# Masked cross-attention, two RWKV layers, and a perceiver block with MLP

A Trainium2 kernel in Tile, and a series of changes to it. Each change is traced through the code, then its result is given.

The kernel keeps the residual `xn` in SBUF as one tile per batch and 128-row block, and passes it through `layer0`, `recurrent` and `layer3`. `recurrent` cuts the two recurrent layers into 16 units of 256 positions; its generators `mixes`, `outputs` and `channels` yield a group and a phase, and `follow` files them in `steps`, so several units overlap while one loop over groups rises. TensorE writes matmuls and transposes to PSUM tiles of a few slots, ScalarE and VectorE empty them, and GpSimd and accumulating DMAs take part of the elementwise work. Engines named in `tc.manual_schedule` keep the order of the code: four engines in the first two stages, and only PE in `layer3`. Semaphores follow from the tile accesses, and a tile gets its slot at its first write, after the earlier holder's last access.

## The inputs

The reference program's inputs, by name, type and shape:

~~~text
x: float32 [4, 512, 512]
ctx_2048: float32 [4, 512, 512]
mask_Bx1xSxS2_ff0: float32 [4, 1, 512, 512]
mask_BxS2_ik0: int32 [4, 512]
L0_xattn_Wq: float32 [512, 512]
L0_xattn_bq: float32 [512]
L0_xattn_Wk: float32 [512, 128]
L0_xattn_bk: float32 [128]
L0_xattn_Wv: float32 [512, 128]
L0_xattn_bv: float32 [128]
L0_xattn_Wo: float32 [512, 512]
L0_xattn_bo: float32 [512]
L0_xattn_gamma: float32 [512]
L0_xattn_beta: float32 [512]
L1_xattn_ln1_w: float32 [512]
L1_xattn_ln1_b: float32 [512]
L1_xattn_ln2_w: float32 [512]
L1_xattn_ln2_b: float32 [512]
L1_xattn_maa_x: float32 [512]
L1_xattn_maa_w: float32 [512]
L1_xattn_maa_k: float32 [512]
L1_xattn_maa_v: float32 [512]
L1_xattn_maa_r: float32 [512]
L1_xattn_maa_g: float32 [512]
L1_xattn_maa_w1: float32 [512, 160]
L1_xattn_maa_w2: float32 [5, 32, 512]
L1_xattn_time_decay: float32 [512]
L1_xattn_decay_w1: float32 [512, 64]
L1_xattn_decay_w2: float32 [64, 512]
L1_xattn_faaaa: float32 [32, 16, 1]
L1_xattn_Wr: float32 [512, 512]
L1_xattn_Wk: float32 [512, 512]
L1_xattn_Wv: float32 [512, 512]
L1_xattn_Wg: float32 [512, 512]
L1_xattn_Wo: float32 [512, 512]
L1_xattn_gn_w: float32 [512]
L1_xattn_gn_b: float32 [512]
L1_xattn_fmaa_k: float32 [512]
L1_xattn_fmaa_r: float32 [512]
L1_xattn_fWk: float32 [512, 512]
L1_xattn_fWr: float32 [512, 512]
L1_xattn_fWv: float32 [512, 512]
L2_xattn_ln1_w: float32 [512]
L2_xattn_ln1_b: float32 [512]
L2_xattn_ln2_w: float32 [512]
L2_xattn_ln2_b: float32 [512]
L2_xattn_maa_x: float32 [512]
L2_xattn_maa_w1: float32 [512, 160]
L2_xattn_maa_w2: float32 [5, 32, 512]
L2_xattn_maa_stack: float32 [5, 512]
L2_xattn_time_decay: float32 [512]
L2_xattn_decay_w1: float32 [512, 64]
L2_xattn_decay_w2: float32 [64, 512]
L2_xattn_faaaa: float32 [32, 16]
L2_xattn_Wr: float32 [512, 512]
L2_xattn_Wk: float32 [512, 512]
L2_xattn_Wv: float32 [512, 512]
L2_xattn_Wg: float32 [512, 512]
L2_xattn_Wo: float32 [512, 512]
L2_xattn_gn_w: float32 [512]
L2_xattn_gn_b: float32 [512]
L2_xattn_ffn_maa_k: float32 [512]
L2_xattn_ffn_maa_r: float32 [512]
L2_xattn_ffn_Wk: float32 [512, 512]
L2_xattn_ffn_Wr: float32 [512, 512]
L2_xattn_ffn_Wv: float32 [512, 512]
L3_xattn_q_w: float32 [512, 512]
L3_xattn_q_b: float32 [512]
L3_xattn_kv_w: float32 [512, 1024]
L3_xattn_kv_b: float32 [1024]
L3_xattn_out_w: float32 [512, 512]
L3_xattn_out_b: float32 [512]
L3_xattn_postnorm_w: float32 [512]
L3_xattn_mlp_w1: float32 [512, 2048]
L3_xattn_mlp_b1: float32 [2048]
L3_xattn_mlp_w2: float32 [2048, 512]
L3_xattn_mlp_b2: float32 [512]
~~~

## The kernel

This version passes the check below. Parts that the changes do not touch are left out, as marked.

~~~python
from contextlib import ExitStack
import concourse.bass as bass
import concourse.tile as tile
from concourse import mybir
from concourse._compat import with_exitstack
from concourse.masks import make_identity
F32 = mybir.dt.float32
I32 = mybir.dt.int32
AF = mybir.ActivationFunctionType
ALU = mybir.AluOpType
AX = mybir.AxisListType
PSUM = bass.MemoryType.PSUM
P = 128
B, L, C = 4, 512, 512
KC = C // P
LT = L // P
HS = 16
TS = 256
BUFS = {"mix": 4, "cx": 3}
NW = 4
NVEC = 15
(V_MAAX, V_MAA, V_DECAY, V_LN1W, V_LN1B, V_GNW, V_GNB, V_LN2W, V_LN2B, V_FK, V_FR) = (
# ... lines 23 to 25 left out
def tile_xattn_rwkv_perceiver(ctx: ExitStack, tc: tile.TileContext, t: dict, out: bass.AP):
    nc = tc.nc
    const = ctx.enter_context(tc.tile_pool(name="const", bufs=1))
    xpool = ctx.enter_context(tc.tile_pool(name="xres", bufs=1))
    wpool = ctx.enter_context(tc.tile_pool(name="w", bufs=NW))
    ident = const.tile([P, P], F32, name="ident")
    make_identity(nc, ident)
    mhalf = const.tile([P, TS // 4], F32, name="mhalf")
    nc.gpsimd.memset(mhalf, -0.5)
    def group_mask(n, name):
        g = P // n
        m = const.tile([P, n], F32, name=name)
# ... lines 38 to 46 left out
    xn = [[xpool.tile([P, C], F32, name=f"x_{b}_{lt}") for lt in range(LT)] for b in range(B)]
    def load_w(src, name):
        w = wpool.tile([P, KC, C], F32, tag="w", name=name)
        nc.sync.dma_start(w, src.rearrange("(k p) n -> p k n", p=P))
        return w
    def row_bcast(pool, src, n, name):
        r = pool.tile([P, n], F32, name=name)
        nc.sync.dma_start(r, src[None, :].to_broadcast([P, n]))
        return r
    def mm(ps, pairs):
        for i, (lhsT, rhs) in enumerate(pairs):
            nc.tensor.matmul(ps, lhsT, rhs, start=(i == 0), stop=(i == len(pairs) - 1))
    def inv_sqrt(pool, var, n, scale, eps, tag):
        r = pool.tile([P, n], F32, tag=tag, name=tag)
# ... lines 61 to 63 left out
    def layer_norm(pool, tiles, eps, dst):
        n = len(tiles)
        mv = pool.tile([P, n, 2], F32, tag="ln_mv", name="ln_mv")
        for i, x in enumerate(tiles):
            st = pool.tile([P, 6], F32, tag="ln_st", name="ln_st", bufs=2)
# ... lines 69 to 74 left out
    def psum_tile(shape, name):
        pool, tag = psum["p"]
        return pool.tile(shape, F32, tag=tag, name=name)
    def layer0(ahead, ep):
        NG, NKV, HD = 4, 8, 16
        NR = 4
        with (
            tc.tile_pool(name="l0c", bufs=1) as cp,
            tc.tile_pool(name="l0b", bufs=2) as bp,
            tc.tile_pool(name="l0s", bufs=2) as sp,
            tc.tile_pool(name="l0ps", bufs=7, space=PSUM) as ps_s,
            tc.tile_pool(name="l0po", bufs=1, space=PSUM) as ps_o,
        ):
            wk = cp.tile([P, KC, P], F32, name="wk")
            nc.sync.dma_start(wk, t["L0_Wk"].rearrange("(k p) n -> p k n", p=P))
            bk = cp.tile([P, 1], F32, name="bk")
            nc.sync.dma_start(bk, t["L0_bk"][:, None])
            bq = cp.tile([P, NG], F32, name="bq")
# ... lines 93 to 95 left out
            pm2 = cp.tile([P, 2], F32, name="pm2")
            nc.vector.tensor_reduce(pm2, par, AX.X, ALU.add)
            bkm = cp.tile([P, 2], F32, name="bkm")
            nc.vector.tensor_scalar(bkm, pm2, bk, None, ALU.mult)
            one2 = cp.tile([P, 2], F32, name="one2")
# ... lines 101 to 105 left out
            mxs = cp.tile([P, 2, LT, P], F32, name="mxs")
            nc.gpsimd.memset(mxs, 0.0)
            st = {}
            FIRST, PIECE, TURN, SUMS, LAST = range(5)
# ... lines 110 to 114 left out
            def loads(b):
                nonlocal wq, wv, bv
                d = st[b] = {"q": [None] * NG, "nm": [None] * LT, "nmT": [None] * LT, "o2": None}
                cT = d["cT"] = wpool.tile([P, KC, L], F32, tag="w", name="cT")
# ... lines 119 to 122 left out
                xT = d["xT"] = wpool.tile([P, KC, L], F32, tag="w", name="xT")
                nc.sync.dma_start(xT, t["xT"][:, b * L : (b + 1) * L].rearrange("(k p) n -> p k n", p=P))
                if wv is None:
                    wv = cp.tile([P, KC, P], F32, name="wv")
# ... lines 127 to 129 left out
            def mask(b, lt):
                nm = st[b]["nm"][lt] = bp.tile([P, L], F32, tag="nm", name="nm", bufs=5)
# ... lines 132 to 142 left out
            def rows_again(b):
                rows = wpool.tile([P, KC, C], F32, tag="w", name="rows")
# ... lines 145 to 147 left out
                st[b]["o3"] = sp.tile([P, LT, KC, P], F32, tag="aT", name="o3s", bufs=5)
            def keys(b):
                d = st[b]
                km = d["km"] = bp.tile([P, 2, L], F32, tag="km", name="km")
                pk = ps_s.tile([P, L], F32, tag="s", name="pk")
# ... lines 153 to 157 left out
            def vals(b):
                d = st[b]
                vp = d["vp"] = bp.tile([P, LT, NKV, 2 * HD], F32, tag="vp", name="vp")
                nc.gpsimd.memset(vp, 0.0)
                nc.gpsimd.memset(vp[:, :, :, HD : HD + 1], 1.0)
                pv = ps_s.tile([P, LT, NKV, HD], F32, tag="s", name="pv")
# ... lines 164 to 174 left out
            def query(b, g):
                d = st[b]
                q = d["q"][g] = bp.tile([P, L], F32, tag="q", name="q", bufs=3)
                pq = ps_s.tile([P, L], F32, tag="s", name="pq")
                yield from halves(pq, [(wq[:, k, g * P : (g + 1) * P], d["xT"][:, k, :]) for k in range(KC)])
                nc.scalar.activation(q, pq, AF.Identity, bias=bq[:, g : g + 1], scale=0.25)
            def maskT(b, s):
                d = st[b]
                pt = ps_s.tile([P, L], F32, tag="s", name="ptm")
                for lt in range(LT):
                    nc.tensor.transpose(pt[:, lt * P : (lt + 1) * P], d["nm"][lt][:, s * P : (s + 1) * P], ident)
                nmT = d["nmT"][s] = bp.tile([P, L], F32, tag="nmT", name="nmT", bufs=5)
                nc.scalar.copy(nmT, pt)
            def scores(u):
# ... lines 189 to 191 left out
                for r in range(NR):
                    rs = slice(32 * r, 32 * r + 32)
                    psc = ps_s.tile([P, L], F32, tag="s", name="psc")
# ... lines 195 to 203 left out
                for r in range(NR):
                    sc = sp.tile([P, L], F32, tag="sc", name="sc", bufs=1)
# ... lines 206 to 209 left out
            def lowered(u):
                b, g, a, _ = u
                d = st[b]
                pt = ps_s.tile([P, LT, P], F32, tag="s", name="pmx")
                for lt in range(LT):
                    nc.tensor.transpose(pt[:, lt, :], mxs[:, a, lt, :], ident)
                q2 = d["q2", a] = sp.tile([P, L], F32, tag="q2", name="q2")
                nc.vector.tensor_tensor(q2, d["q"][g], pt.rearrange("p l q -> p (l q)"), ALU.subtract)
            def turned(u, s, aT):
                b, g, a, _ = u
                d = st[b]
                w = sp.tile([P, NR, L], F32, tag="aT", name="aT", bufs=5)
                aT.append(w)
                nmT = d["nmT"][s]
                n = NR if u == units[-1] else 1
                for r in range(NR):
                    rs = slice(32 * r, 32 * r + 32)
                    pst = ps_s.tile([P, L], F32, tag="s", name="pst")
                    nc.tensor.matmul(
                        pst,
                        d["km"][rs, a, s * P : (s + 1) * P],
                        d["q2", a][rs, :],
                        start=True,
                        stop=True,
                        tile_position=(32 * r, 0),
                    )
                    if r < n:
                        nc.vector.tensor_tensor(w[:, r, :], pst, nmT, ALU.add)
                    else:
                        nc.scalar.copy(w[:, r, :], pst)
                if n < NR:
                    nc.gpsimd.tensor_tensor(
                        w[:, n:, :], w[:, n:, :], nmT[:, None, :].to_broadcast([P, NR - n, L]), ALU.add
                    )
            def weights(s, aT):
                w = aT[s].rearrange("p r l -> p (r l)")
                nc.scalar.activation(w, w, AF.Exp)
            def values(u, aT, po, s):
                b, g, a, _ = u
                for r in range(NR):
                    nc.tensor.matmul(
                        po[32 * r : 32 * r + 32, :],
                        st[b]["vp"][:, s, 2 * r + a, :],
                        aT[s][:, r, :],
                        start=(s == 0),
                        stop=(s == LT - 1),
                        tile_position=(0, 32 * r),
                    )
            def outputs(u, po):
                b, g, a, _ = u
                d = st[b]
                o1 = sp.tile([P, L], F32, tag="o1", name="o1")
                nc.scalar.copy(o1, po)
                yield 1, PIECE
                pn = ps_s.tile([P, LT, NR, 2 * HD], F32, tag="s", name="pn")
                for lt in range(LT):
                    nc.tensor.transpose(
                        pn[:, lt].rearrange("p r d -> p (r d)"), o1[:, lt * P : (lt + 1) * P], ident
                    )
                yield 0, LAST
                if d["o2"] is None:
                    d["o2"] = [
                        sp.tile([P, NR, 2, NG, HD], F32, tag="o2", name="o2", bufs=2 * LT) for _ in range(LT)
                    ]
                rs = sp.tile([P, LT, NR], F32, tag="rs", name="rs")
                nc.vector.reciprocal(rs, pn[:, :, :, HD])
                for lt in range(LT):
                    nc.vector.tensor_tensor(
                        d["o2"][lt][:, :, a, g, :],
                        pn[:, lt, :, :HD],
                        rs[:, lt, :, None].to_broadcast([P, NR, HD]),
                        ALU.mult,
                    )
            def finish(b, lt):
                x = xn[b][lt]
                bo, gamma, beta = st[b]["rows"]
                final = b + 1 == B
                nc.gpsimd.tensor_tensor(x, x, bo, ALU.add)
                o2 = st[b]["o2"][lt].rearrange("p r a g d -> p (r a g d)")
                pt = ps_s.tile([P, KC, P], F32, tag="s", name="pt2")
                for k in range(KC):
                    nc.tensor.transpose(pt[:, k, :], o2[:, k * P : (k + 1) * P], ident)
                y = st[b]["o3"][:, lt] if final else sp.tile([P, KC, P], F32, tag="o1", name="o3")
                nc.scalar.copy(y, pt)
                yield (1 + lt if final else 2), PIECE
                pp = ps_s.tile([P, C], F32, tag="s", name="pp")
                pairs = [(y[:, k, :], wo[:, k, :]) for k in range(KC)]
                if final:
                    mm(pp, pairs)
                else:
                    yield from halves(pp, pairs)
                yield 0, LAST
                nc.vector.tensor_tensor(x, pp, x, ALU.add)
                if not final:
                    yield 1, LAST
                mv = ep.tile([P, 2, 2], F32, tag="mv_mix", name="ln_mv")[:, 0]
                s6 = ep.tile([P, 6], F32, tag="ln_st", name="ln_st", bufs=4)
                nc.vector.bn_stats(s6, x)
                nc.vector.bn_aggr(mv, s6)
                rstd = inv_sqrt(ep, mv[:, 1:2], 1, 1.0, 1e-6, "rs_mix")
                yield 1, LAST
                nc.vector.tensor_scalar(x, x, mv[:, 0:1], rstd, ALU.subtract, ALU.mult)
                nc.gpsimd.tensor_tensor(x, x, gamma, ALU.mult)
                nc.gpsimd.tensor_tensor(x, x, beta, ALU.add)
            units = [(b, g, a, lt) for b in range(B) for g in range(NG) for a in range(2) for lt in range(LT)]
            NU = len(units) // B
# ... lines 316 to 318 left out
            def spread(i, gen):
                at = next(gen, None)
                if at:
                    later(i + at[0], at[1], spread, i + at[0], gen)
            def piece(i, f, *args):
                later(i, PIECE, lambda: spread(i, f(*args)))
            def values_of(u, aT, s, box):
                if s == 0:
                    box.append(ps_o.tile([P, L], F32, tag="o", name="po"))
                values(u, aT, box[0], s)
# ... lines 329 to 381 left out
    def recurrent(lp, ep):
        NI = 4
        NT = TS // P
        units = [(li, b, hf) for li in (1, 2) for b in range(B) for hf in range(L // TS)]
        orders = {1: "wkvrg", 2: "kwvrg"}
        G = 2 * NI
        TP = TS // 2
        EARLY, SOON, MID, LATE = range(4)
        mp = sp = pvr = pyp = W = A = None
        k32 = group_mask(32, "k32")
        ksel = lp.tile([P, 4, 32], F32, name="ksel")
        nc.vector.tensor_copy(ksel, k32[:, None, :].to_broadcast([P, 4, 32]))
        kself = ksel.rearrange("p a h -> p (a h)")
        g32 = lp.tile([P, 32], F32, name="g32")
        nc.vector.tensor_reduce(g32, ident.rearrange("p (a h) -> p h a", a=4), AX.X, ALU.add)
        gm32 = lp.tile([P, 32], F32, name="gm32")
        nc.vector.tensor_scalar(gm32, g32, 1.0 / HS, None, ALU.mult)
        vsel = lp.tile([P, 32, 4], F32, name="vsel")
        nc.vector.tensor_copy(vsel, g32[:, :, None].to_broadcast([P, 32, 4]))
        vself = vsel.rearrange("p h a -> p (h a)")
        gsel = lp.tile([P, 4, 32], F32, name="gsel")
        nc.vector.tensor_copy(gsel, g32[:, None, :].to_broadcast([P, 4, 32]))
        gself = gsel.rearrange("p a h -> p (a h)")
        gmean = lp.tile([P, P], F32, name="gmean")
        nc.vector.tensor_scalar(gmean, gself, 1.0 / HS, None, ALU.mult)
        rp = lp.tile([P, TS], F32, name="rp")
        nc.gpsimd.memset(rp, 0.0)
        stT = lp.tile([P, KC, B, 2], F32, name="stT")
# ... lines 410 to 412 left out
        def load_small(li):
            n = f"L{li}_"
            d = small[li] = {}
            vec = d["vec"] = lp.tile([P, KC, NVEC], F32, tag="vec", name=n + "vec", bufs=2)
            nc.sync.dma_start(vec, t[n + "vec"].rearrange("(k p) v -> p k v", p=P))
            vk = d["vk"] = lp.tile([P, NI, NVEC], F32, tag="veck", name=n + "veck", bufs=2)
            nc.sync.dma_start(vk, t[n + "vec"].rearrange("(p i) v -> p i v", i=NI))
            u = d["u"] = lp.tile([P, NI], F32, tag="u", name=n + "u", bufs=2)
            nc.sync.dma_start(u, t[n + "u"].rearrange("h (a i) -> (h a) i", i=NI))
            vp = lp.tile([P, NI, NVEC], F32, tag="vecp", name=n + "vecp", bufs=1)
# ... lines 423 to 426 left out
            gn = d["gn"] = lp.tile([P, NI, 2], F32, tag="gnv", name=n + "gn", bufs=2)
            nc.vector.tensor_scalar(gn, vp[:, :, V_GNW : V_GNB + 1], 0.5, None, ALU.mult)
            w1 = d["w1"] = lp.tile([P, KC, 160], F32, tag="w1", name=n + "w1")
            nc.sync.dma_start(w1, t[n + "maa_w1"].rearrange("(k p) n -> p k n", p=P))
            w2 = d["w2"] = lp.tile([P, C], F32, tag="w2", name=n + "w2")
            nc.sync.dma_start(w2, t[n + "maa_w2"][0:4].rearrange("f d c -> (f d) c"))
            dw1 = d["dw1"] = lp.tile([P, KC, 64], F32, tag="dw1", name=n + "dw1")
            nc.sync.dma_start(dw1, t[n + "decay_w1"].rearrange("(k p) n -> p k n", p=P))
            dw2 = d["dw2"] = lp.tile([96, C], F32, tag="dw2", name=n + "dw2")
# ... lines 436 to 438 left out
        yield
        def perm(w, i):
            return w.rearrange("p (m i) -> p i m", i=NI)[:, i]
        def flat(a):
            return a.rearrange("p a l -> p (a l)")
        def pairs(a):
            return a.rearrange("p i (m o) -> p i o m", o=2)
        def firsts(a):
            return a[:, :, :TP]
        def seconds(a):
            return a[:, :, TP:]
        def stats(tag, tiles):
            mv = ep.tile([P, NT, 2], F32, tag="mv_" + tag, name="ln_mv")
            for i, x in enumerate(tiles):
                s6 = ep.tile([P, 6], F32, tag="ln_st", name="ln_st", bufs=4)
                nc.vector.bn_stats(s6, x)
                nc.vector.bn_aggr(mv[:, i, :], s6)
            nm = mv[:, :, 0]
            nc.vector.tensor_scalar(nm, nm, -1.0, None, ALU.mult)
            rstd = inv_sqrt(ep, mv[:, :, 1], NT, 1.0, 1e-5, "rs_" + tag)
            nc.gpsimd.tensor_tensor(nm, nm, rstd, ALU.mult)
            return nm, rstd
        def scaled(tag, tiles, nm, rstd):
            if mp:
                z = mp.tile([P, NT, C], F32, tag=tag, name="z", bufs=BUFS[tag])
            else:
                z = wpool.tile([P, 2, NT, C], F32, tag="w", name="z0")[:, 0]
            for i, x in enumerate(tiles):
                nc.scalar.activation(
                    z[:, i], x, AF.Identity, bias=nm[:, i : i + 1], scale=rstd[:, i : i + 1]
                )
            return z
        def turned(z, vec, xa, wi, bi):
            for k in range(0, KC, 2):
                pt = psum_tile([P, 2, NT, P], "ptn")
                for a in range(2):
                    for i in range(NT):
                        nc.tensor.transpose(pt[:, a, i, :], z[:, i, (k + a) * P : (k + a + 1) * P], ident)
                for a in range(2):
                    nc.scalar.activation(
                        xa[:, k + a],
                        pt[:, a].rearrange("p i l -> p (i l)"),
                        AF.Identity,
                        bias=vec[:, k + a, bi : bi + 1],
                        scale=vec[:, k + a, wi : wi + 1],
                    )
        def added(dst, src):
            nc.gpsimd.dma_start(dst, src, accum_op=ALU.add)
        def shift(sx, cur, before):
            nc.gpsimd.tensor_tensor(sx[:, :, 1:], cur[:, :, : TS - 1], cur[:, :, 1:], ALU.subtract)
            nc.gpsimd.tensor_tensor(sx[:, :, 0], before, cur[:, :, 0], ALU.subtract)
        st = {}
        def mixes(q):
# ... lines 492 to 499 left out
            cur = lp.tile([P, KC, TS], F32, tag="xa", name="xa")
# ... lines 501 to 506 left out
            last = d["last"] = ep.tile([P, KC], F32, tag="last", name="last")
            nc.scalar.copy(last, cur[:, :, TS - 1])
            yield -11 if q == 1 else -9, MID
            if mp:
                sx = mp.tile([P, KC, TS], F32, tag="sx", name="sx", bufs=1)
            else:
                both = wpool.tile([P, 2, KC, TS], F32, tag="w", name="sx0")
# ... lines 514 to 516 left out
            if mp:
                mix = mp.tile([P, KC, TS], F32, tag="mix", name="mixx", bufs=BUFS["mix"])
# ... lines 519 to 523 left out
            th = lp.tile([P, 2, TS], F32, tag="th", name="th")
# ... lines 525 to 539 left out
            def second(pair):
                for x in pair:
                    ms[x] = mp.tile([P, KC, TS], F32, tag="mix", name="mix_" + x, bufs=BUFS["mix"])
                for k in range(0, KC, 2):
                    pms = {x: psum_tile([P, 2, TS], "pmm") for x in pair}
                    for a in range(2):
                        for x in pair:
                            f = order.index(x)
                            r, w = (32 * f, c["w2"]) if f < 4 else (64, c["dw2"])
                            nc.tensor.matmul(
                                pms[x][:, a, :],
                                w[r : r + 32, (k + a) * P : (k + a + 1) * P],
                                th[r : r + 32, f // 4, :],
                                start=True,
                                stop=True,
                                tile_position=(r, 0),
                            )
                    for x in pair:
                        i = V_MAA + order.index(x)
                        for a in range(2):
                            nc.scalar.activation(
                                ms[x][:, k + a, :], pms[x][:, a, :], AF.Identity, bias=vec[:, k + a, i : i + 1]
                            )
            def mixed(pair):
                for x in pair:
                    nc.vector.tensor_tensor(ms[x], ms[x], sx, ALU.mult)
                    if q:
                        added(ms[x], cur)
                    else:
                        nc.vector.tensor_tensor(ms[x], ms[x], cur, ALU.add)
            def product(x):
                dst = d[x] = mp.tile(full, F32, tag="o_" + x, name="o_" + x, bufs=1 if x == "v" else 2)
# ... lines 572 to 604 left out
            def gated():
                for dst, pm in gates:
                    nc.vector.scalar_tensor_tensor(dst, dst, 1.0, pm, ALU.add, ALU.mult)
# ... lines 608 to 610 left out
            second("vr")
            yield -7, LATE
            mixed("wk")
            yield -6, LATE
            if hf == 0:
                S = d["S"] = sp.tile([P, NI, HS], F32, tag="S", name="S")
# ... lines 617 to 619 left out
                )
            pm = psum_tile([P, TS], "pm")
            mm(pm[:64], [(c["dw1"][:, k], ms["w"][:, k, :]) for k in range(KC)])
            td = sp.tile([64, TS], F32, tag="td", name="td", bufs=1)
            nc.scalar.activation(td, pm[:64], AF.Tanh)
            mixed("vr")
            yield -5, EARLY
            w = d["w"] = mp.tile(full, F32, tag="o_w", name="o_w", bufs=1)
            mg = ms["g"] = mp.tile([P, KC, TS], F32, tag="mix", name="mix_g", bufs=BUFS["mix"])
            ig = V_MAA + order.index("g")
            for i in range(0, NI, 2):
                pm, pmg = psum_tile([P, 2, TS], "pm"), psum_tile([P, 2, TS], "pmm")
                for a in range(2):
                    nc.tensor.matmul(
                        pm[:, a, :], perm(c["dw2"][:64], i + a), td, start=True, stop=True, tile_position=(0, 0)
                    )
                    nc.tensor.matmul(
                        pmg[:, a, :],
                        c["dw2"][64:96, (i + a) * P : (i + a + 1) * P],
                        th[64:96, 1, :],
                        start=True,
                        stop=True,
                        tile_position=(64, 0),
                    )
                for a in range(2):
                    nc.scalar.activation(
                        w[:, i + a, :].rearrange("p (o m) -> p o m", o=2),
                        pairs(pm)[:, a],
                        AF.Exp,
                        bias=c["vk"][:, i + a, V_DECAY : V_DECAY + 1],
                    )
                for a in range(2):
                    nc.scalar.activation(mg[:, i + a, :], pmg[:, a, :], AF.Identity, bias=vec[:, i + a, ig : ig + 1])
            nc.scalar.activation(w, w, AF.Exp, scale=-1.0)
            yield -5, MID
            product("k")
            yield -4, MID
            if q > 0:
                product("v")
            else:
                ruk = mp.tile(full, F32, tag="mix", name="ruk", bufs=BUFS["mix"])
                product("r")
            yield -4, LATE
            mixed("g")
            yield -3, MID
            if q > 0:
                ruk = mp.tile(full, F32, tag="mix", name="ruk", bufs=BUFS["mix"])
                product("r")
            else:
                product("v")
                repeated(0, 0)
            yield -2, EARLY
            k, r = d["k"], d["r"]
            nc.gpsimd.tensor_tensor(ruk, ruk, k, ALU.mult)
            rk = mp.tile([P, NI, TP], F32, tag="rk", name="rk", bufs=1)
            nc.vector.tensor_tensor(rk, seconds(r), firsts(k), ALU.mult)
            D = d["D"] = mp.tile([P, NI, TP], F32, tag="D", name="D", bufs=1)
            nc.vector.tensor_tensor(D, firsts(w), seconds(w), ALU.mult)
            nc.vector.tensor_tensor(seconds(r), seconds(r), firsts(w), ALU.mult)
            if q > 0:
                yield -2, MID
                product("g")
            yield -2, LATE
            nc.vector.tensor_tensor(firsts(k), firsts(k), seconds(w), ALU.mult)
            if q > 0:
                gated()
            yield 0, EARLY
            pm = psum_tile([P, TS + TP], "al")
            mm(pm[:, :TS], [(kself, ruk[:, i, :]) for i in range(NI)])
            mm(pm[:, TS:], [(kself, rk[:, i, :]) for i in range(NI)])
            al = sp.tile([P, TS], F32, tag="al", name="al", bufs=1)
            nc.scalar.copy(al, pm[:, :TS])
            yield 0, SOON
            nc.vector.tensor_tensor(
                rk, firsts(d["v"]), pm[:, None, TS:].to_broadcast([P, NI, TP]), ALU.mult
            )
            yield 0, LATE
            y = d["y"] = mp.tile(full, F32, tag="y", name="y")
            nc.gpsimd.tensor_tensor(y, d["v"], al[:, None, :].to_broadcast(full), ALU.mult)
            nc.gpsimd.tensor_tensor(seconds(y), seconds(y), rk, ALU.add)
            if q == 0:
# ... lines 701 to 704 left out
        def repeated(q, e):
            vr = vrs[q, e] = pvr.tile([P, 4, 2, TS], F32, tag="vr", name="vr")
            v = st[q]["v"]
            for a in range(4):
                rs = slice(32 * a, 32 * a + 32)
                nc.tensor.matmul(
                    vr[:, a].rearrange("p f l -> p (f l)"),
                    vself[rs],
                    flat(v[rs, 2 * e : 2 * e + 2, :]),
                    start=True,
                    stop=True,
                    tile_position=(32 * a, 0),
                )
        kvs, ys = {}, {}
        def begun(g):
# ... lines 720 to 723 left out
            kv = kvs[g] = mp.tile([P, 8, TP + 1], F32, tag="kv", name="kv")
# ... lines 725 to 744 left out
        def scan(g):
# ... lines 746 to 751 left out
            for h in range(2):
                y = ys[g, h] = mp.tile([P, 4, 2, TP], F32, tag="ry", name="ry", bufs=4)
# ... lines 754 to 759 left out
        def summed(g):
            q, e, i = place(g)
            d = st[q]
            if i == 0:
                d["py"] = pyp.tile([P, 2, TS], F32, tag="y", name="py")
            for a in range(4):
                nc.tensor.matmul(
# ... lines 767 to 770 left out
                    stop=(i == NI - 1),
                    tile_position=(0, 32 * a),
                )
            del ys[g, 0], ys[g, 1]
# ... lines 775 to 778 left out
        def outputs(q):
            li, b, hf = units[q]
            n = f"L{li}_"
            c, d = small[li], st[q]
            y = d["y"]
            NQ = TS // 4
            full = [P, NI, TS]
            mean = sp.tile([P, TS], F32, tag="mean", name="mean", bufs=1)
            nc.gpsimd.tensor_tensor(mean, y[:, 0, :], y[:, 1, :], ALU.add)
            yield 8, LATE
            for i in range(2, NI):
                nc.gpsimd.tensor_tensor(mean, mean, y[:, i, :], ALU.add)
            yield 9, EARLY
            pm = psum_tile([P, TS], "pmean")
            mm(pm, [(gmean, mean)])
            nc.scalar.copy(mean, pm)
            yield 9, LATE
            nc.vector.tensor_tensor(y, y, mean[:, None, :].to_broadcast(full), ALU.subtract)
            yield 10, EARLY
            sq = mp.tile(full, F32, tag="cx", name="sq", bufs=BUFS["cx"])
            nc.scalar.activation(sq, y, AF.Square)
            yield 10, SOON
            var = psum_tile([P, NQ], "var")
            for i in range(NI):
                for a in range(4):
                    nc.tensor.matmul(
                        var[32 * a : 32 * a + 32],
                        gm32,
# ... lines 807 to 812 left out
            rstd = sp.tile([P, NQ], F32, tag="gn_rs", name="gn_rs")
# ... lines 814 to 823 left out
            bc = sp.tile([P, TS], F32, tag="mean", name="bc", bufs=1)
# ... lines 825 to 828 left out
            yg = mp.tile(full, F32, tag="cx", name="yg", bufs=BUFS["cx"])
# ... lines 830 to 839 left out
            wo = wpool.tile([P, NI, C], F32, tag="w", name=n + "wo")
# ... lines 841 to 845 left out
            for lt in range(NT):
                pm = psum_tile([P, C], "pm")
                mm(pm, [(yg[:, i, lt * P : (lt + 1) * P], wo[:, i, :]) for i in range(NI)])
                pms.append(pm)
            yield 15, LATE
            for lt in range(NT):
                x = xn[b][hf * NT + lt]
                nc.vector.tensor_tensor(x, pms[lt], x, ALU.add)
        def channels(q):
            li, b, hf = units[q]
            n = f"L{li}_"
            vec, d = small[li]["vec"], st[q]
            xs = xn[b][hf * NT : (hf + 1) * NT]
            nm, rstd = stats("cx", xs)
            yield 21, EARLY
            z = scaled("cx", xs, nm, rstd)
            yield 22, EARLY
            cur = mp.tile([P, KC, TS], F32, tag="xc", name="xc", bufs=1)
            turned(z, vec, cur, V_LN2W, V_LN2B)
            last = d["lastc"] = sp.tile([P, KC], F32, tag="lastc", name="lastc")
            nc.scalar.copy(last, cur[:, :, TS - 1])
            yield 22, MID
            sx = mp.tile([P, KC, TS], F32, tag="sxc", name="sxc", bufs=1)
            shift(sx, cur, stT[:, :, b, 0] if hf == 0 else st[q - 1]["lastc"])
            def shifted(name, i):
                dst = mp.tile([P, KC, TS], F32, tag="cx", name=name, bufs=BUFS["cx"])
                for k in range(KC):
                    nc.scalar.activation(dst[:, k], sx[:, k], AF.Copy, scale=vec[:, k, i : i + 1])
                added(dst, cur)
                return dst
            yield 23, EARLY
            xk = shifted("xk", V_FK)
            yield 23, LATE
            xr = shifted("xr", V_FR)
            yield 24, MID
            kk = mp.tile([P, KC, TS], F32, tag="cx", name="kk", bufs=BUFS["cx"])
            fk = load_w(t[n + "fWk"], n + "fk")
# ... lines 883 to 907 left out
            for lt in range(NT):
                nc.vector.scalar_tensor_tensor(rr[:, lt], rr[:, lt], 1.0, pvs[lt], ALU.add, ALU.mult)
            yield 27, LATE
            for lt in range(NT):
                added(xs[lt], rr[:, lt])
# ... lines 913 to 916 left out
        steps = {}
        def follow(q, at, gen):
            g, ph = at
            steps.setdefault((G * q + g, ph), []).append((q, gen))
        follow(0, at, first)
        for q in range(len(units)):
            if q > 0:
                follow(q, (-13 if q == 1 else -11, LATE), mixes(q))
            follow(q, (6, LATE), outputs(q))
            follow(q, (19, LATE), channels(q))
        end = G * len(units)
        with (
            tc.tile_pool(name="rm", bufs=2) as mp,
            tc.tile_pool(name="rs", bufs=2) as sp,
            tc.tile_pool(name="rpv", bufs=1, space=PSUM) as pvr,
            tc.tile_pool(name="rpy", bufs=1, space=PSUM) as pyp,
            tc.tile_pool(name="rpp", bufs=3, space=PSUM) as pp,
        ):
            psum["p"] = pp, "p"
            W = [mp.tile([P, 8, TP + 1], F32, tag=f"W{i}", name=f"W{i}", bufs=1) for i in range(2)]
            A = mp.tile([P, 8, TP + 1], F32, tag="A", name="A", bufs=1)
            for z in (*W, A):
                nc.gpsimd.memset(z[:, :, 0:1], 0.0)
            for g in range(at[0], end + 28):
                if 0 < g <= end:
# ... lines 942 to 955 left out
    def layer3():
        NH, HD, N = 16, 32, 2 * L
        NB = N // P
        NR = 4
        T2 = 2 * P
        with (
            tc.tile_pool(name="l3c", bufs=1) as cp,
            tc.tile_pool(name="l3b", bufs=1) as bp,
            tc.tile_pool(name="l3s", bufs=2) as sp,
            tc.tile_pool(name="l3ps", bufs=7, space=PSUM) as ps_s,
            tc.tile_pool(name="l3po", bufs=1, space=PSUM) as ps_o,
        ):
            cols = cp.tile([P, KC, 3], F32, name="cols3")
# ... lines 969 to 971 left out
            ones = cp.tile([P, 32], F32, name="ones")
            nc.gpsimd.memset(ones, 1.0)
            zeros = cp.tile([P, L], F32, name="zeros")
            nc.gpsimd.memset(zeros, 0.0)
            ob = row_bcast(cp, t["L3_ob"], C, "ob")
            b1 = cp.tile([P, 4 * KC], F32, name="b1")
# ... lines 978 to 980 left out
            def begin(b):
                d = st[b]
                cT = d["cT"] = bp.tile([P, KC, L], F32, tag="cT", name="cT")
                nc.sync.dma_start(cT, t["ctxT"][:, b * L : (b + 1) * L].rearrange("(k p) n -> p k n", p=P))
                mi = sp.tile([P, L], I32, tag="sc", name="mi")
                nc.sync.dma_start(mi, t["mask3"][b : b + 1, :].to_broadcast([P, L]))
                nm = bp.tile([P, L], F32, tag="nm", name="nm", bufs=2)
                nc.vector.tensor_scalar(nm, mi, 0.0, 1e30, ALU.is_equal, ALU.mult)
                d["nm"] = nm, zeros
                mci = bp.tile([P, LT], I32, tag="mci", name="mci", bufs=2)
                nc.sync.dma_start(mci, t["mask3"][b].rearrange("(s p) -> p s", p=P))
                mc = d["mc"] = bp.tile([P, LT], F32, tag="mc", name="mc", bufs=2)
                nc.vector.tensor_scalar(mc, mci, 0.0, -1e30, ALU.is_equal, ALU.mult)
                xT = d["xT"] = bp.tile([P, KC, L], F32, tag="xT", name="xT")
                for k in range(KC):
                    pt = ps_s.tile([P, L], F32, tag="s", name="ptx")
                    for i in range(LT):
                        nc.tensor.transpose(pt[:, i * P : (i + 1) * P], xn[b][i][:, k * P : (k + 1) * P], ident)
                    nc.scalar.copy(xT[:, k, :], pt)
                    if k % 2:
                        yield
            def prep(b, m):
                d = st[b]
                ms = slice(m * P, (m + 1) * P)
                w3 = {}
                for x in "qkv":
                    w3[x] = bp.tile([P, KC, P], F32, tag="w3" + x, name="w3" + x)
                    nc.sync.dma_start(w3[x], t["L3_W" + x][:, ms].rearrange("(k p) n -> p k n", p=P))
                q = d["q", m] = bp.tile([P, L], F32, tag="q", name="q", bufs=3)
                pm = ps_s.tile([P, L], F32, tag="s", name="pq")
                mm(pm, [(w3["q"][:, k, :], d["xT"][:, k, :]) for k in range(KC)])
                nc.scalar.activation(q, pm, AF.Identity, bias=cols[:, m, 0:1], scale=-1.0 / HD)
                yield
                kT = d["k", m] = bp.tile([P, 2, L], F32, tag="kT", name="kT", bufs=3)
                v = d["v", m] = bp.tile([P, NB, P], F32, tag="v", name="v", bufs=3)
                for a, src in enumerate((d["cT"], d["xT"])):
                    pm = ps_s.tile([P, L], F32, tag="s", name="pk")
                    mm(pm, [(w3["k"][:, k, :], src[:, k, :]) for k in range(KC)])
                    nc.scalar.activation(kT[:, a, :], pm, AF.Identity, bias=cols[:, m, 1:2])
                    yield
                    pm = ps_s.tile([P, LT, P], F32, tag="s", name="pv")
                    for j in range(LT):
                        mm(pm[:, j, :], [(src[:, k, j * P : (j + 1) * P], w3["v"][:, k, :]) for k in range(KC)])
                    nc.vector.tensor_tensor(
                        v[:, a * LT : (a + 1) * LT, :],
                        pm,
                        vb[:, None, ms].to_broadcast([P, LT, P]),
                        ALU.add,
                    )
                    yield
            def row_scores(lhsT, rhs, name):
                ps = []
                for r in range(NR):
                    rs = slice(32 * r, 32 * r + 32)
                    psc = ps_s.tile([P, L], F32, tag="s", name=name)
# ... lines 1036 to 1038 left out
            def least(u, lt, a):
                b, m = u
                d = st[b]
                if (lt, a) == (0, 0):
                    d["mx", m] = sp.tile([P, 2, LT, NR], F32, tag="mx", name="mx", bufs=2)
                mx = d["mx", m]
                ps = row_scores(d["q", m][:, lt * P : (lt + 1) * P], d["k", m][:, a, :], "psc")
                for r in range(NR):
                    sc = sp.tile([P, L], F32, tag="sc", name="sc", bufs=2)
# ... lines 1048 to 1057 left out
            def spread(u):
                b, m = u
                d = st[b]
                mb = d["mb"] = sp.tile([P, NR, L], F32, tag="mb", name="mb", bufs=1)
                for r in range(NR):
                    pb = ps_s.tile([P, L], F32, tag="s", name="pb")
                    for lt in range(LT):
                        nc.tensor.transpose(
                            pb[:, lt * P : (lt + 1) * P], d["mx", m][:, 1, lt, r : r + 1].to_broadcast([P, P]), ident
                        )
                    nc.scalar.copy(mb[:, r, :], pb)
            def turned(u, s):
                b, m = u
                d = st[b]
                ps = row_scores(d["k", m][:, s // LT, s % LT * P : (s % LT + 1) * P], d["q", m], "pst")
                w = d["w", s] = sp.tile([P, NR, L], F32, tag="aT", name="aT", bufs=3)
                for r in range(NR):
                    nc.vector.tensor_tensor(w[:, r, :], ps[r], d["mb"][:, r, :], ALU.subtract)
                wf = w.rearrange("p r l -> p (r l)")
                if s < LT:
                    nc.scalar.activation(wf, wf, AF.Exp, bias=d["mc"][:, s : s + 1], scale=-1.0)
                else:
                    nc.scalar.activation(wf, wf, AF.Exp, scale=-1.0)
                if s == 1:
                    acc = d["acc", m] = sp.tile([P, NR, L], F32, tag="acc", name="acc", bufs=1)
                    nc.gpsimd.tensor_tensor(acc, d["w", 0], w, ALU.add)
                elif s > 1:
                    nc.gpsimd.tensor_tensor(d["acc", m], d["acc", m], w, ALU.add)
            def columns(po, lhsT, rhs, **kw):
                for r in range(NR):
                    nc.tensor.matmul(
                        po[32 * r : 32 * r + 32, :], lhsT(r), rhs[:, r, :], tile_position=(0, 32 * r), **kw
                    )
            def values(u, s):
                b, m = u
                d = st[b]
                if s == 0:
                    d["po"] = ps_o.tile([P, L], F32, tag="o", name="po")
                v = d["v", m]
                columns(
                    d["po"], lambda r: v[:, s, 32 * r : 32 * r + 32], d["w", s], start=(s == 0), stop=(s == NB - 1)
                )
                if s == NB - 1:
                    if "y" not in d:
                        d["y"] = bp.tile([P, KC, L], F32, tag="y", name="y")
                    nc.scalar.copy(d["y"][:, m, :], d["po"])
            def counted(u):
                b, m = u
                d = st[b]
                pn = ps_s.tile([P, L], F32, tag="s", name="pn")
                columns(pn, lambda r: ones, d["acc", m], start=True, stop=True)
                rs = d["rs", m] = sp.tile([P, L], F32, tag="sc", name="rs")
                nc.vector.reciprocal(rs, pn)
            def divided(u):
                b, m = u
                d = st[b]
                y = d["y"][:, m, :]
                nc.vector.tensor_tensor(y, y, d["rs", m], ALU.mult)
            def finish(b):
# ... lines 1117 to 1120 left out
                for lt in range(LT):
                    pm = ps_s.tile([P, C], F32, tag="s", name="pout")
                    mm(pm, [(y[:, k, lt * P : (lt + 1) * P], wo[:, k, :]) for k in range(KC)])
                    x = xn[b][lt]
                    ao = sp.tile([P, C], F32, tag="ao", name="ao", bufs=4)
                    nc.vector.tensor_tensor(ao, pm, ob, ALU.add)
                    nc.vector.tensor_tensor(ao, ao, x, ALU.add)
                    sq = sp.tile([P, C], F32, tag="sc", name="sq")
                    ss = sp.tile([P, 1], F32, tag="ss", name="ss")
                    nc.scalar.activation(sq, ao, AF.Square, accum_out=ss)
                    rstd = inv_sqrt(sp, ss, 1, 1.0 / C, 1e-6, "rms")
                    nc.vector.tensor_scalar(ao, ao, rstd, None, ALU.mult)
                    nc.gpsimd.tensor_tensor(x, x, b2, ALU.add)
                    aos.append(ao)
                    yield
                for h in range(L // T2):
                    nT = bp.tile([P, KC, T2], F32, tag="nT", name="nT", bufs=2)
                    for k in range(0, KC, 2):
                        pt = ps_s.tile([P, 2, 2, P], F32, tag="s", name="ptn")
# ... lines 1140 to 1154 left out
                for h in range(L // T2):
                    nT = nTs[h]
                    for j in range(4):
                        m1 = load_w(t["L3_W1"][:, j * C : (j + 1) * C], f"l3_m1_{j}")
                        hT = bp.tile([P, KC, T2], F32, tag="hT", name="hT", bufs=2)
                        for m in range(0, KC, 2):
                            pm = ps_s.tile([P, 2, T2], F32, tag="s", name="ph")
# ... lines 1162 to 1170 left out
                        for i in range(2):
                            lt = 2 * h + i
                            pm = ps_s.tile([P, C], F32, tag="s", name="po2")
                            mm(pm, [(hT[:, k, i * P : (i + 1) * P], m2[:, k, :]) for k in range(KC)])
                            nc.vector.tensor_tensor(xn[b][lt], pm, xn[b][lt], ALU.add)
                            if j == 3:
                                nc.sync.dma_start(out[b, lt * P : (lt + 1) * P, :], xn[b][lt])
                            yield
            def chain(*gens):
                for x in gens:
                    yield from x
            def piece(*gens):
                return any(next(x, NB) is None for x in gens)
            units = [(b, m) for b in range(B) for m in range(KC)]
            NU = NB * len(units)
            def behind(i):
                if i < NU - NB * (KC - 1) + 2:
                    return 38 * ((1 - i) % (NB * KC)) // (NB * KC)
                return sum(0.75 if j < NU - NB else 1.35 if j < NU else 2 for j in range(i + 1, NU + NB))
            LAG = 2
            for _ in chain(begin(0), prep(0, 0)):
                pass
            early = rest = iter(())
            left = 0
            for i in range(NU + NB + LAG):
                n, s = divmod(i, NB)
                u, old = [units[j] if 0 <= j < len(units) else None for j in (n, n - 1)]
                if u and s == 0:
                    for _ in early:
                        pass
                    b, m = u
                    if m + 1 < KC:
                        early = prep(b, m + 1)
                    elif b + 1 < B:
                        early = chain(begin(b + 1), prep(b + 1, 0))
                w, ws = divmod(i - NB - LAG, NB)
                if u and ws == 0 and w and w % KC == 0:
                    for _ in rest:
                        pass
                    rest = finish(w // KC - 1)
                    left = 38
                if u:
                    least(u, s // 2, s % 2)
                if piece(early):
                    pass
                elif piece(rest):
                    left -= 1
                if old:
                    if s == 0:
                        spread(old)
                if ws == NB - 1 and 0 <= w < len(units):
                    counted(units[w])
                if old:
                    turned(old, s)
                if left > min(34, behind(i)) and piece(rest):
                    left -= 1
                if 0 <= w < len(units):
                    values(units[w], ws)
                    if ws == NB - 1:
                        divided(units[w])
            for _ in rest:
                pass
            for _ in finish(B - 1):
                pass
    E = mybir.EngineType
    with (
        tc.manual_schedule(engines={E.PE, E.DVE, E.Activation, E.Pool}),
        tc.tile_pool(name="rl", bufs=1) as lp,
        tc.tile_pool(name="rt", bufs=2) as ep,
    ):
        ahead = recurrent(lp, ep)
        layer0(ahead, ep)
        for _ in ahead:
            pass
    with tc.manual_schedule(engines={E.PE}):
        layer3()
# ... lines 1247 to 1287 left out
def kernel(**inputs):
# ... lines 1289 to 1293 left out
    for name, a in _layout({k: np.asarray(v) for k, v in inputs.items()}).items():
        arrays[f"in_{name}"] = a
        aps[name] = nc.dram_tensor(f"in_{name}", a.shape, mybir.dt.from_np(a.dtype), kind="ExternalInput").ap()
    out = nc.dram_tensor("out", (B, L, C), F32, kind="ExternalOutput").ap()
# ... lines 1298 to 1302 left out
~~~

## The check

Each version is built for the chip and then run in the instruction-level simulator with its race detector on. The run must end, and the outputs must be finite and agree with the reference within bounds. A version can fail by a data race (a PSUM bank conflict among them), a semaphore race, a deadlock, NaN or inf, wrong values, a read of memory that it has not written, or a refusal by the build. The simulator fills memory that was never written with NaN and refuses most reads of bytes that still belong to an earlier tile. Tile gives a tile its slot at its first write; tiles of one tag take their slots in the order in which the code first writes them, while other ready work may be reordered; a deadlock over slots is found when the kernel is built.

## Change 1, to the kernel above

~~~diff
--- before.py
+++ after.py
@@ -648,11 +648,11 @@
                         AF.Exp,
                         bias=c["vk"][:, i + a, V_DECAY : V_DECAY + 1],
                     )
-                for a in range(2):
-                    nc.scalar.activation(mg[:, i + a, :], pmg[:, a, :], AF.Identity, bias=vec[:, i + a, ig : ig + 1])
             nc.scalar.activation(w, w, AF.Exp, scale=-1.0)
             yield -5, MID
             product("k")
+            yield -5, LATE
+            second("g")
             yield -4, MID
             if q > 0:
                 product("v")
@@ -783,14 +783,9 @@
             y = d["y"]
             NQ = TS // 4
             full = [P, NI, TS]
+            pm = psum_tile([P, TS], "pmean")
+            mm(pm, [(gmean, y[:, i, :]) for i in range(NI)])
             mean = sp.tile([P, TS], F32, tag="mean", name="mean", bufs=1)
-            nc.gpsimd.tensor_tensor(mean, y[:, 0, :], y[:, 1, :], ALU.add)
-            yield 8, LATE
-            for i in range(2, NI):
-                nc.gpsimd.tensor_tensor(mean, mean, y[:, i, :], ALU.add)
-            yield 9, EARLY
-            pm = psum_tile([P, TS], "pmean")
-            mm(pm, [(gmean, mean)])
             nc.scalar.copy(mean, pm)
             yield 9, LATE
             nc.vector.tensor_tensor(y, y, mean[:, None, :].to_broadcast(full), ALU.subtract)
@@ -922,7 +917,7 @@
         for q in range(len(units)):
             if q > 0:
                 follow(q, (-13 if q == 1 else -11, LATE), mixes(q))
-            follow(q, (6, LATE), outputs(q))
+            follow(q, (9, EARLY), outputs(q))
             follow(q, (19, LATE), channels(q))
         end = G * len(units)
         with (
~~~

The change fills `ms["g"]` through `second("g")` after `product("k")`, leaves the `pmg` matmuls without a reader, and computes the group mean with four accumulating matmuls in `outputs`, now started at `(9, EARLY)`. Two things are to be checked: whether the unread `pmg` and unwritten `mg` leave the `p` and `mix` slots obtainable, and whether all four slices of `y` are final when the `gmean` matmuls read them.

The first `mg` tile has no write left, and a slot is taken at the first write, so it holds none of the four `mix` slots. `second("g")` rebinds `ms["g"]` and writes slices 0 to 3. `order.index("g")` is 4 in both orders, which selects `th[64:96, 1, :]` and rows 64 to 95 of `c["dw2"]`, the operands of the `pmg` matmuls. Its first write comes after `mm(pm[:64], ...)`, the printed last use of `ms["w"]`, and before `mixed("g")` at `(-4, LATE)`. Each `pmg` tile is one bank, written by two matmuls and read by nothing, so its `p` slot is released once they complete.

The unchanged kernel, given as passing, reads slices 0 and 1 of `y` at `(6, LATE)` and slices 2 and 3 after `yield 8, LATE`. At `(9, EARLY)` all four are therefore final, and the subtraction that overwrites `y` stands after `yield 9, LATE`. `mm` sets `start` for the first slice only, so the other three accumulate and the product equals that of the summed slices. `nc.scalar.copy(mean, pm)` then empties the slot.

Verdict: it passes the check.

Result: the version passed the check.

## Change 2, to the kernel above

~~~diff
--- before.py
+++ after.py
@@ -625,22 +625,10 @@
             mixed("vr")
             yield -5, EARLY
             w = d["w"] = mp.tile(full, F32, tag="o_w", name="o_w", bufs=1)
-            mg = ms["g"] = mp.tile([P, KC, TS], F32, tag="mix", name="mix_g", bufs=BUFS["mix"])
-            ig = V_MAA + order.index("g")
             for i in range(0, NI, 2):
-                pm, pmg = psum_tile([P, 2, TS], "pm"), psum_tile([P, 2, TS], "pmm")
+                pm = psum_tile([P, 2, TS], "pm")
                 for a in range(2):
-                    nc.tensor.matmul(
-                        pm[:, a, :], perm(c["dw2"][:64], i + a), td, start=True, stop=True, tile_position=(0, 0)
-                    )
-                    nc.tensor.matmul(
-                        pmg[:, a, :],
-                        c["dw2"][64:96, (i + a) * P : (i + a + 1) * P],
-                        th[64:96, 1, :],
-                        start=True,
-                        stop=True,
-                        tile_position=(64, 0),
-                    )
+                    mm(pm[:, a, :], [(perm(c["dw2"][:64], i + a), td)])
                 for a in range(2):
                     nc.scalar.activation(
                         w[:, i + a, :].rearrange("p (o m) -> p o m", o=2),
@@ -648,11 +636,11 @@
                         AF.Exp,
                         bias=c["vk"][:, i + a, V_DECAY : V_DECAY + 1],
                     )
-                for a in range(2):
-                    nc.scalar.activation(mg[:, i + a, :], pmg[:, a, :], AF.Identity, bias=vec[:, i + a, ig : ig + 1])
             nc.scalar.activation(w, w, AF.Exp, scale=-1.0)
             yield -5, MID
             product("k")
+            yield -5, LATE
+            second("g")
             yield -4, MID
             if q > 0:
                 product("v")
@@ -1073,6 +1061,10 @@
                 w = d["w", s] = sp.tile([P, NR, L], F32, tag="aT", name="aT", bufs=3)
                 for r in range(NR):
                     nc.vector.tensor_tensor(w[:, r, :], ps[r], d["mb"][:, r, :], ALU.subtract)
+            def weights(u, s):
+                b, m = u
+                d = st[b]
+                w = d["w", s]
                 wf = w.rearrange("p r l -> p (r l)")
                 if s < LT:
                     nc.scalar.activation(wf, wf, AF.Exp, bias=d["mc"][:, s : s + 1], scale=-1.0)
@@ -1097,22 +1089,21 @@
                 columns(
                     d["po"], lambda r: v[:, s, 32 * r : 32 * r + 32], d["w", s], start=(s == 0), stop=(s == NB - 1)
                 )
-                if s == NB - 1:
-                    if "y" not in d:
-                        d["y"] = bp.tile([P, KC, L], F32, tag="y", name="y")
-                    nc.scalar.copy(d["y"][:, m, :], d["po"])
             def counted(u):
                 b, m = u
                 d = st[b]
-                pn = ps_s.tile([P, L], F32, tag="s", name="pn")
+                pn = d["pn"] = ps_s.tile([P, L], F32, tag="s", name="pn")
                 columns(pn, lambda r: ones, d["acc", m], start=True, stop=True)
-                rs = d["rs", m] = sp.tile([P, L], F32, tag="sc", name="rs")
-                nc.vector.reciprocal(rs, pn)
+            def inverted(u):
+                d = st[u[0]]
+                rs = d["rs"] = sp.tile([P, L], F32, tag="sc", name="rs")
+                nc.vector.reciprocal(rs, d["pn"])
             def divided(u):
                 b, m = u
                 d = st[b]
-                y = d["y"][:, m, :]
-                nc.vector.tensor_tensor(y, y, d["rs", m], ALU.mult)
+                if "y" not in d:
+                    d["y"] = bp.tile([P, KC, L], F32, tag="y", name="y")
+                nc.vector.tensor_tensor(d["y"][:, m, :], d["po"], d["rs"], ALU.mult)
             def finish(b):
                 d = st[b]
                 y = d["y"]
@@ -1222,8 +1213,12 @@
                     counted(units[w])
                 if old:
                     turned(old, s)
+                if ws == NB - 1 and 0 <= w < len(units):
+                    inverted(units[w])
                 if left > min(34, behind(i)) and piece(rest):
                     left -= 1
+                if old:
+                    weights(old, s)
                 if 0 <= w < len(units):
                     values(units[w], ws)
                     if ws == NB - 1:
~~~

The change fills `ms["g"]` through `second("g")` after `product("k")`, and in `layer3` splits exponentials into `weights` and reciprocals into `inverted`, with `divided` multiplying `po` directly into `y`. Two things are to be checked: whether `pn`, `rs` and `po` keep their slots from `counted` through `divided`, and whether `counted` reads each unit's finished `acc` before `weights` writes the next one into its single slot.

With `NB` 8 and `LAG` 2, unit w reaches `ws` 7 at i = 8(w+2)+1, where s is 1 and `old` is unit w+1. That trip runs `counted`, `turned`, `inverted`, `weights`, `values`, `divided`. `pn` holds one of seven `s` slots, which leaves six for the four score tiles of `turned`, and its reciprocal waits only for the `ones` matmuls and an `sc` slot. `rs` holds one of two `sc` slots; the printed `sc` tile that can fall before `divided` is `sq`, which nothing reads back, so the other slot serves it. `po` is read by `divided` in that trip, and its successor is first written at `ws` 0 of the next trip.

The last add into unit w's `acc` is in `weights` at i = 8(w+1)+7. At s = 0 neither `s == 1` nor `s > 1` holds, so nothing touches `acc`. At i = 8(w+2)+1 `counted` reads it, and `weights(old, 1)` stands later in the same trip. The new `acc` takes the single slot after those matmuls, which need finished adds and one `s` slot.

Verdict: it passes the check.

Result: the version passed the check.

## Change 3, to the kernel above

~~~diff
--- before.py
+++ after.py
@@ -859,12 +859,12 @@
             nm, rstd = stats("cx", xs)
             yield 21, EARLY
             z = scaled("cx", xs, nm, rstd)
-            yield 22, EARLY
+            yield 22, MID
             cur = mp.tile([P, KC, TS], F32, tag="xc", name="xc", bufs=1)
             turned(z, vec, cur, V_LN2W, V_LN2B)
             last = d["lastc"] = sp.tile([P, KC], F32, tag="lastc", name="lastc")
             nc.scalar.copy(last, cur[:, :, TS - 1])
-            yield 22, MID
+            yield 22, LATE
             sx = mp.tile([P, KC, TS], F32, tag="sxc", name="sxc", bufs=1)
             shift(sx, cur, stT[:, :, b, 0] if hf == 0 else st[q - 1]["lastc"])
             def shifted(name, i):
@@ -922,7 +922,7 @@
         for q in range(len(units)):
             if q > 0:
                 follow(q, (-13 if q == 1 else -11, LATE), mixes(q))
-            follow(q, (6, LATE), outputs(q))
+            follow(q, (9, EARLY), outputs(q))
             follow(q, (19, LATE), channels(q))
         end = G * len(units)
         with (
~~~

The change moves two `channels` steps to later phases within group 22 and starts `outputs` at `(9, EARLY)` instead of `(6, LATE)`, leaving the yields inside `outputs` as they were. Two things are to be checked: whether `sx`, `cur` and `lastc` are ready in the order `shift` needs, and whether every step `outputs` yields, beginning with `yield 8, LATE`, is still ahead of the loop when filed in `steps`.

`channels` now yields `(22, MID)` and then `(22, LATE)`, two distinct rising steps before `(23, EARLY)`. `turned` fills `cur` and `nc.scalar.copy` fills `lastc` at the first; `shift` reads `cur` at the second. The previous unit wrote its `lastc` eight groups earlier. Its `sx` was, in the printed lines, last read in `shifted("xr", V_FR)`, after `yield 23, LATE`, seven groups before the single `sxc` slot is wanted again. This place holds.

`follow` files `outputs(q)` under group 8q+9 with phase `EARLY`. On its first resumption the generator adds slices 0 and 1 of `y` into `mean` and yields `(8, LATE)`, which `follow` files under 8q+8. The printed loop over groups is `for g in range(at[0], end + 28)`; it rises, and stands at 8q+9 when that entry is made. Group 8q+8 never comes again, so the generator is not resumed.

The `gmean` product, `yg`, the `wo` matmuls and `nc.vector.tensor_tensor(x, pms[lt], x, ALU.add)` are never issued, in any of the 16 units. Each recurrent layer loses its time-mixing residual: `channels` reads `xn` without it, and the output is wrong.

Verdict: it gives wrong values.

Result: the version gave wrong values.

~~~text
output 0 (4, 512, 512): relative error 2.861e-01 (under 2e-2 is asked for); farthest at (0, 70, 329): 3.93166446685791 for 0.356639564037323
~~~
